# A change to a kernel

A Trainium2 kernel in Tile for eight cores. Each change is traced through the code before it is run; then its result is given, and at the end why.

## The inputs

From the reference program:

~~~python
kernel_name = 'mk_conv_seq_d2_conv_nchw384_70bf76'
~~~

The reference program's inputs, by name, type and shape, before any split over the cores:

~~~text
x: bfloat16 [8, 384, 32, 32]
L0_conv_w_qkv: bfloat16 [1152, 384]
L0_conv_b_qkv: bfloat16 [1152]
L0_conv_w_proj: bfloat16 [384, 384]
L0_conv_b_proj: bfloat16 [384]
L0_conv_g1: bfloat16 [384]
L0_conv_beta1: bfloat16 [384]
L0_conv_g2: bfloat16 [384]
L0_conv_beta2: bfloat16 [384]
L0_conv_w_fc1: bfloat16 [1536, 384]
L0_conv_b_fc1: bfloat16 [1536]
L0_conv_w_fc2: bfloat16 [384, 1536]
L0_conv_b_fc2: bfloat16 [384]
L1_conv_dw_w: bfloat16 [384, 1, 7, 7]
L1_conv_dw_b: bfloat16 [384]
L1_conv_ln_w: bfloat16 [384]
L1_conv_ln_b: bfloat16 [384]
L1_conv_w1: bfloat16 [384, 1536]
L1_conv_b1: bfloat16 [1536]
L1_conv_grn_gamma: bfloat16 [1536]
L1_conv_grn_beta: bfloat16 [1536]
L1_conv_w2: bfloat16 [1536, 384]
L1_conv_b2: bfloat16 [384]
~~~

## The kernel

This version passes the check below.

~~~python
from collections import deque
import concourse.bass as bass
from concourse import mybir
from concourse.libnrt import PhysicalAddress, get_dma_mask_from_physical, logical_to_physical_core_id
from concourse.masks import make_identity
BF = mybir.dt.bfloat16
F32 = mybir.dt.float32
I32 = mybir.dt.int32
ACT = mybir.ActivationFunctionType
OP = mybir.AluOpType
AX = mybir.AxisListType
ENG = mybir.EngineType
C = 384
HID = 1536
NT = 1024
HT = 512
SCALE = 48 ** -0.5
SAFE = 1e25
PW = 38
PR = 40
CHUNKS = ((0, 13), (13, 23), (23, 32))
def input_shard_spec():
    return {"x": (("core_a", "core_b", "hbm"), None, None, None)}
class Filler:
    def __init__(self):
        self.q = deque()
        self.budget = 0.0
        self.last = -100
    def add(self, cost, fn, dl, gap=0):
        self.q.append((cost, fn, dl, gap))
    def _pop(self, now):
        cost, fn, _, _ = self.q.popleft()
        fn()
        self.budget -= cost
        self.last = now
    def force(self, now):
        while any(u[2] <= now for u in self.q):
            self._pop(now)
    def pump(self, now):
        cum, need = 0.0, 0.0
        for cost, _, dl, _ in self.q:
            cum += cost
            need = max(need, cum / max(1, dl - now))
        self.budget = min(self.budget, 0.0) + need
        while self.q and self.budget > 0 and now - self.last >= self.q[0][3]:
            self._pop(now)
    def flush(self):
        while self.q:
            self._pop(0)
def kernel(tc, ins, outs):
    nc = tc.nc
    out = outs[0]
    V, S, G, T, SY = nc.vector, nc.scalar, nc.gpsimd, nc.tensor, nc.sync
    with tc.sbuf_pool(name="const", bufs=1) as cp, tc.sbuf_pool(name="main", bufs=1) as mp, \
            tc.tile_pool(name="dram", bufs=1, space=bass.MemoryType.DRAM) as dp:
        l0bg = tc.sbuf_pool(name="l0b", bufs=1, side="right")
        lb = l0bg.__enter__()
        l0ag = tc.sbuf_pool(name="l0a", bufs=1)
        la = l0ag.__enter__()
        pools = []
        def open_psum(name, **kw):
            g = tc.psum_pool(name=name, bufs=1, reuse_waits="tile")
            pools.append((g, g.__enter__(), kw))
        def close_psum():
            pools.pop()[0].__exit__(None, None, None)
        def mm(dt=F32):
            _, pool, kw = pools[-1]
            return pool.tile([128, 512], dt, name="mm", tag="mm", bufs=kw["mm"])
        open_psum("pa", mm=1)
        pa = pools[-1][1]
        x = mp.tile([128, 3, NT], BF, name="x")
        xin = ins["x"][0].rearrange("(t p) h w -> p t (h w)", p=128)
        stE = cp.tile([128, 128], BF, name="stE")
        V.memset(stE[:], 0.0)
        V.memset(stE[0:4, 48:49], 1.0)
        V.memset(stE[0:4, 112:113], 1.0)
        ones = cp.tile([128, 128], BF, name="ones")
        V.memset(ones[:], 1.0)
        bq = ins["L0_conv_b_qkv"]
        wqkv = la.tile([128, 3, 3 * C], BF, name="wqkv")
        wq_in = ins["L0_conv_w_qkv"]
        for q in range(2):
            SY.dma_start(out=x[:, :, q * 256:(q + 1) * 256], in_=xin[:, :, q * 256:(q + 1) * 256])
        S.dma_start(out=stE[8:11, :], in_=ins["L0_conv_g1"].rearrange("(t p) -> t p", p=128))
        S.dma_start(out=stE[11:14, :], in_=ins["L0_conv_beta1"].rearrange("(t p) -> t p", p=128))
        SY.dma_start_transpose(out=wqkv[:, :, C:2 * C], in_=wq_in[C:2 * C, :])
        SY.dma_start_transpose(out=wqkv[:, :, 0:C], in_=wq_in[0:C, :])
        for (r0, o0) in ((0, C), (4, 0)):
            G.dma_start(out=stE[r0:r0 + 4, :].rearrange("m (e s) -> m e s", s=64)[:, :, 0:48],
                        in_=bq[o0:o0 + C].rearrange("(m e d) -> m e d", e=2, d=48))
        SY.dma_start(out=x[:, :, HT:], in_=xin[:, :, HT:])
        SY.dma_start_transpose(out=wqkv[:, :, 2 * C:3 * C], in_=wq_in[2 * C:3 * C, :])
        S.preload_act_table_set("natural_log_exp_and_others")
        ident = cp.tile([128, 128], BF, name="ident")
        make_identity(nc, ident[:])
        epsc = {}
        for e in (1e-5, 1e-6):
            epsc[e] = cp.tile([128, 1], F32, name=f"eps{len(epsc)}")
            G.memset(epsc[e][:], e)
        wqk = la.tile([128, 3, 8, 2, 64], BF, name="wqk")
        for kt in range(3):
            G.memset(wqk[:, kt, :, :, 48:64], 0.0)
        vt = la.tile([128, 8, 8, 50], BF, name="vt")
        G.memset(vt[:, :, :, 48:50], 1.0)
        identf = cp.tile([128, 128], F32, name="identf")
        V.tensor_copy(out=identf[:], in_=ident[:])
        wproj = lb.tile([128, 3, C], BF, name="wproj")
        wf1 = lb.tile([128, 3, HID], BF, name="wf1")
        wf2 = lb.tile([128, 12, C], BF, name="wf2")
        w1 = cp.tile([128, 3, HID], BF, name="w1")
        w2 = cp.tile([128, 12, C], BF, name="w2")
        SY.dma_start_transpose(out=wproj[:], in_=ins["L0_conv_w_proj"][:, :])
        SY.dma_start_transpose(out=wf1[:], in_=ins["L0_conv_w_fc1"][:, :])
        SY.dma_start_transpose(out=wf2[:], in_=ins["L0_conv_w_fc2"][:, :])
        SY.dma_start(out=w1[:], in_=ins["L1_conv_w1"].rearrange("(t p) d -> p t d", p=128))
        SY.dma_start(out=w2[:], in_=ins["L1_conv_w2"].rearrange("(t p) d -> p t d", p=128))
        wsel = cp.tile([128, 12, 2, 7], BF, name="wsel")
        V.memset(wsel[:], 0.0)
        dw = ins["L1_conv_dw_w"].rearrange("(g c) o kh kw -> c g (o kh) kw", c=32)
        for s in range(4):
            for gy in range(2):
                if s + 4 * gy < 7:
                    SY.dma_start(out=wsel[32 * s:32 * s + 32, :, gy, :], in_=dw[:, :, s + 4 * gy, :])
        names = ["L0_conv_b_proj", "L0_conv_g2", "L0_conv_beta2", "L0_conv_b_fc1", "L0_conv_b_fc2", "L1_conv_dw_b",
                 "L1_conv_ln_w", "L1_conv_ln_b", "L1_conv_b1", "L1_conv_grn_gamma", "L1_conv_grn_beta", "L1_conv_b2"]
        vecin = {n: ins[n] for n in names}
        vecin["b_v"] = bq[2 * C:3 * C]
        names = ["b_v"] + names
        stA = cp.tile([128, 128], BF, name="stA")
        V.memset(stA[:], 0.0)
        col = {}
        r = 0
        for n in names:
            k = vecin[n].shape[0] // 128
            col[n] = r
            r += k
        yp = cp.tile([128, 3, PR, PW], BF, name="yp")
        def late_loads():
            for n in names:
                k = vecin[n].shape[0] // 128
                G.dma_start(out=stA[col[n]:col[n] + k, :], in_=vecin[n].rearrange("(t p) -> t p", p=128))
            G.memset(yp[:], 0.0)
        vecE = cp.tile([128, 32], F32, name="vecE")
        vecs = cp.tile([128, 128], F32, name="vecs")
        def vc(n, i):
            return vecs[:, col[n] + i: col[n] + i + 1]
        mask = cp.tile([128, 32], BF, name="mask")
        wc = cp.tile([128, 12, 14, 32], BF, name="wc")
        gbeta = cp.tile([128, 12], BF, name="gbeta")
        b2p = cp.tile([128, 3], F32, name="b2p")
        def late_vecs():
            tpA = mm(BF)
            T.transpose(tpA[:, 0:128], stA[:], ident[:])
            V.tensor_copy(out=vecs[:], in_=tpA[:, 0:128])
            V.tensor_copy(out=gbeta[:], in_=vecs[:, col["L1_conv_grn_beta"]:col["L1_conv_grn_beta"] + 12])
            G.tensor_tensor(out=mask[:], in0=ident[:, 0:32], in1=ident[:, 32:64], op=OP.add)
            G.tensor_tensor(out=mask[:], in0=mask[:], in1=ident[:, 64:96], op=OP.add)
            G.tensor_tensor(out=mask[:], in0=mask[:], in1=ident[:, 96:128], op=OP.add)
            for g in range(12):
                G.tensor_tensor(out=wc[:, g], in0=mask[:].unsqueeze(1).broadcast_to([128, 14, 32]),
                                in1=wsel[:, g].rearrange("p a b -> p (a b)").unsqueeze(2).broadcast_to([128, 14, 32]),
                                op=OP.mult)
        def emit_b2():
            ps = mm()
            for co in range(3):
                for k in range(12):
                    T.matmul(ps[:, co:co + 1], lhsT=w2[:, k, co * 128:(co + 1) * 128], rhs=gbeta[:, k:k + 1],
                             start=k == 0, stop=k == 11)
            V.tensor_tensor(out=b2p[:], in0=ps[:, 0:3], in1=vecs[:, col["L1_conv_b2"]:col["L1_conv_b2"] + 3], op=OP.add)
        def layernorm(n, src, dst, gcol, bcol, eps, alloc, act_help=False, split=False):
            st = {}
            def sums():
                st["ps"] = ps = alloc()
                for ct in range(3):
                    T.matmul(ps[:, 0:n], lhsT=ones[:], rhs=src(ct), start=ct == 0, stop=ct == 2)
                if not split:
                    cen()
            def cen():
                ps = st["ps"]
                st["xc"] = xc = mp.tile([128, 3, HT], BF, name="xc", tag="ln_xc", bufs=2)
                sq = mp.tile([128, 3, HT], BF, name="sq", tag="ln_sq", bufs=2)
                st["sq"] = sq
                for ct in range(3):
                    V.scalar_tensor_tensor(out=xc[:, ct, 0:n], in0=ps[:, 0:n], scalar=-1.0 / C, in1=src(ct), op0=OP.mult,
                                           op1=OP.add)
                    if act_help:
                        S.activation(out=sq[:, ct, 0:n], in_=xc[:, ct, 0:n], func=ACT.Square)
                    else:
                        V.tensor_tensor(out=sq[:, ct, 0:n], in0=xc[:, ct, 0:n], in1=xc[:, ct, 0:n], op=OP.mult)
            def sqs():
                st["ps2"] = ps2 = alloc()
                for ct in range(3):
                    T.matmul(ps2[:, 0:n], lhsT=ones[:], rhs=st["sq"][:, ct, 0:n], start=ct == 0, stop=ct == 2)
            def fin():
                xc, ps2 = st["xc"], st["ps2"]
                lnv = mp.tile([128, HT], F32, name="lnv", tag="ln_v", bufs=2)
                rs = mp.tile([128, HT], BF, name="rs", tag="ln_r", bufs=2)
                S.activation(out=lnv[:, 0:n], in_=ps2[:, 0:n], func=ACT.Ln, bias=epsc[eps][:], scale=1.0 / C)
                S.activation(out=rs[:, 0:n], in_=lnv[:, 0:n], func=ACT.Exp, scale=-0.5)
                for ct in range(3):
                    V.tensor_tensor(out=xc[:, ct, 0:n], in0=xc[:, ct, 0:n], in1=rs[:, 0:n], op=OP.mult)
                    if act_help and ct == 1:
                        S.activation(out=dst(ct), in_=xc[:, ct, 0:n], func=ACT.Identity, scale=gcol(ct), bias=bcol(ct))
                    else:
                        V.tensor_scalar(out=dst(ct), in0=xc[:, ct, 0:n], scalar1=gcol(ct), scalar2=bcol(ct), op0=OP.mult,
                                        op1=OP.add)
            return (sums, cen, sqs, fin) if split else (sums, sqs, fin)
        xn = mp.tile([128, 3, NT], BF, name="xn")
        qk = la.tile([128, 8, NT], BF, name="qk")
        h = lb.tile([128, 12, HT], BF, name="h")
        ot = lb.tile([128, 3, NT], BF, name="ot")
        otok = la.tile([128, 4, C], BF, name="otok")
        db = mp.tile([128, 2, 2, 4, 2, 4], F32, name="db")
        sl = [slice(0, HT), slice(HT, NT)]
        ordered = tc.manual_schedule(engines={ENG.PE, ENG.Activation, ENG.Pool})
        ordered.__enter__()
        wt = mm()
        def warm(n):
            for _ in range(n):
                T.matmul(wt[:].rearrange("p (a b) -> p a b", b=128), lhsT=ones[:],
                         rhs=ones[:].unsqueeze(1).broadcast_to([128, 4, 128]), start=True, stop=True)
        def al0():
            return pa.tile([128, 2, HT], F32, name="s", tag="s", bufs=3)[:, 0]
        def alo():
            return pa.tile([128, 512], F32, name="o", tag="o", bufs=1)
        def ln1(t, n, alloc, help_, split=False):
            return layernorm(n, lambda ct: x[:, ct, t:t + n], lambda ct: xn[:, ct, t:t + n],
                             lambda ct: vecE[:, 8 + ct:9 + ct], lambda ct: vecE[:, 11 + ct:12 + ct], 1e-5, alloc, help_, split)
        def wqk_copy(m, eng):
            o0 = 96 * m
            for kt in range(3):
                eng(out=wqk[:, kt, m, :, 0:48], in_=wqkv[:, kt, o0:o0 + 96].rearrange("p (e d) -> p e d", d=48))
        la1, lb1, lc1 = ln1(0, 256, al0, True), ln1(256, 256, al0, True), ln1(HT, HT, alo, False, True)
        warm(5)
        la1[0]()
        lb1[0]()
        warm(2)
        la1[1]()
        lb1[1]()
        tpE = pa.tile([128, 2, HT], BF, name="s", tag="s", bufs=3)
        T.transpose(tpE[:, 0, 0:128], stE[:], ident[:])
        V.tensor_copy(out=vecE[:], in_=tpE[:, 0, 0:32])
        dve_order = tc.manual_schedule(engines={ENG.DVE})
        lc1[0]()
        dve_order.__enter__()
        la1[2]()
        lb1[2]()
        for m in (4, 0, 5, 1, 6, 2, 7, 3):
            wqk_copy(m, G.tensor_copy)
        late_loads()
        warm(5)
        def qk_part(m, t, n, alloc=mm):
            ps = alloc()
            for kt in range(3):
                T.matmul(ps[:, 0:n], lhsT=wqk[:, kt, m].rearrange("p e d -> p (e d)"), rhs=xn[:, kt, t:t + n], start=kt == 0,
                         stop=kt == 2)
            bcol = (m - 4) if m >= 4 else 4 + m
            V.tensor_scalar(out=qk[:, m, t:t + n], in0=ps[:, 0:n], scalar1=vecE[:, bcol:bcol + 1], scalar2=None, op0=OP.add)
        def qk_unit(m, f):
            qk_part(m, f * HT, HT)
        def v_unit(t):
            ps = mm()
            for kt in range(3):
                T.matmul(ps[:, 0:C], lhsT=xn[:, kt, t * 128:(t + 1) * 128], rhs=wqkv[:, kt, 2 * C:3 * C],
                         start=kt == 0, stop=kt == 2)
            V.tensor_copy(out=vt[:, t, :, 0:48], in_=ps[:, 0:C].rearrange("p (h d) -> p h d", h=8))
        qk_part(4, 0, 256, al0)
        warm(3)
        qk_part(4, 256, 256, al0)
        warm(2)
        qk_unit(0, 0)
        lc1[1]()
        dve_order.__exit__(None, None, None)
        def fallback(qb):
            with tc.For_i(0, 4, hint_engines=()) as p:
                kc = la.tile([128, NT], BF, name="kc", tag="kc", bufs=1)
                qc = la.tile([128, HT], BF, name="qc", tag="qc", bufs=1)
                vcur = la.tile([128, 8, 2, 50], BF, name="vcur", tag="vcur", bufs=1)
                V.tensor_copy(out=kc[:], in_=qk[:, bass.ds(p + 4, 1), :].rearrange("p o n -> p (o n)"))
                V.tensor_copy(out=qc[:], in_=qk[:, bass.ds(p, 1), sl[qb]].rearrange("p o n -> p (o n)"))
                V.tensor_copy(out=vcur[:], in_=vt[:, :, bass.ds(p * 2, 2), :])
                rm = la.tile([128, 8], F32, name="rm", tag="rm", bufs=1)
                for e in range(2):
                    hp = slice(64 * e, 64 * e + 48)
                    for t in range(4):
                        two = la.tile([128, 2], F32, name="two", tag="two", bufs=2)
                        for kh in range(2):
                            ps = mm()
                            T.matmul(ps[:], lhsT=qc[hp, t * 128:(t + 1) * 128], rhs=kc[hp, sl[kh]], start=True, stop=True)
                            V.tensor_reduce(out=two[:, kh:kh + 1], in_=ps[:], axis=AX.X, op=OP.max)
                        V.tensor_reduce(out=rm[:, e * 4 + t:e * 4 + t + 1], in_=two[:], axis=AX.X, op=OP.max, negate=True)
                ps = mm()
                T.transpose(ps[0:8, 0:128], rm[:], identf[:])
                rmT = la.tile([8, 128], BF, name="rmT", tag="rmT", bufs=1)
                V.tensor_copy(out=rmT[:], in_=ps[0:8, 0:128])
                for e in range(2):
                    SY.dma_start(out=qc[64 * e + 48:64 * e + 49, :].rearrange("o (t q) -> o t q", t=4),
                                 in_=rmT[4 * e:4 * e + 4, :])
                for e in range(2):
                    hp = slice(64 * e, 64 * e + 49)
                    Pf = la.tile([128, 8, HT], BF, name="Pf", tag="Pf", bufs=1)
                    for kt in range(8):
                        ps = mm()
                        T.matmul(ps[:], lhsT=kc[hp, kt * 128:(kt + 1) * 128], rhs=qc[hp, :], start=True, stop=True)
                        S.activation(out=Pf[:, kt], in_=ps[:], func=ACT.Exp, scale=SCALE)
                    o = mm()
                    ov = o[:].rearrange("p (q d) -> p q d", d=128)
                    for q in range(4):
                        for kt in range(8):
                            T.matmul(ov[:, q, 0:49], lhsT=Pf[:, kt, q * 128:(q + 1) * 128],
                                     rhs=vcur[:, kt, e, 0:49],
                                     start=kt == 0, stop=kt == 7)
                    rf = la.tile([128, 4, 1], F32, name="rf", tag="rf", bufs=2)
                    V.reciprocal(out=rf[:], in_=ov[:, :, 48:49])
                    V.tensor_tensor(out=otok[:, :, bass.ds(p * 96 + e * 48, 48)], in0=ov[:, :, 0:48],
                                    in1=rf[:].broadcast_to([128, 4, 48]), op=OP.mult)
        def av_groups(qb, p, P):
            o = pa.tile([128, 2, 4, 64], F32, name="o", tag="o", bufs=1)
            for e in range(2):
                for q in range(4):
                    for kt in range(8):
                        T.matmul(o[:, e, q, 0:49], lhsT=P[:, kt, e, q * 128:(q + 1) * 128],
                                 rhs=vt[:, kt, 2 * p + e, 0:49], start=kt == 0, stop=kt == 7)
                    if e == 0 or q < 3:
                        yield
            V.tensor_copy(out=db[:, qb, 0, p], in_=o[:, :, :, 48])
            V.reciprocal(out=db[:, qb, 1, p], in_=db[:, qb, 0, p])
            for e in range(2):
                V.tensor_tensor(out=otok[:, :, p * 96 + e * 48:p * 96 + e * 48 + 48], in0=o[:, e, :, 0:48],
                                in1=db[:, qb, 1, p, e].unsqueeze(2).broadcast_to([128, 4, 48]), op=OP.mult)
        def flag_max(qb):
            dm = mp.tile([128, 1], F32, name=f"dm{qb}")
            V.tensor_reduce(out=dm[:], in_=db[:, qb].rearrange("p k a e q -> p (k a e q)"), axis=AX.X, op=OP.max)
            return dm
        def flag_calc(qb, dm):
            nT = mm()
            T.transpose(nT[0:1, 0:128], dm[:], identf[:])
            nm2 = mp.tile([1, 1], F32, name=f"nm{qb}")
            V.tensor_reduce(out=nm2[:], in_=nT[0:1, 0:128], axis=AX.X, op=OP.max)
            flag = mp.tile([1, 1], I32, name=f"flag{qb}")
            V.tensor_scalar(out=flag[:], in0=nm2[:], scalar1=SAFE, scalar2=None, op0=OP.is_gt)
            return flag
        def guard(qb, flag):
            fv = nc.values_load(flag[0:1, 0:1], engines=[ENG.PE, ENG.Activation, ENG.DVE, ENG.SP, ENG.Pool], min_val=0, max_val=1,
                                skip_runtime_bounds_check_because="a comparison result")
            with tc.If(fv != 0):
                fallback(qb)
        def o_transpose(qb, ct):
            tp = mm(BF)
            for q in range(4):
                T.transpose(tp[:, q * 128:(q + 1) * 128], otok[:, q, ct * 128:(ct + 1) * 128], ident[:])
            V.tensor_scalar(out=ot[:, ct, sl[qb]], in0=tp[:], scalar1=vc("b_v", ct), scalar2=None, op0=OP.add)
        def proj(f, co):
            ps = mm()
            for kt in range(3):
                T.matmul(ps[:], lhsT=wproj[:, kt, co * 128:(co + 1) * 128], rhs=ot[:, kt, sl[f]], start=kt == 0, stop=kt == 2)
            V.scalar_tensor_tensor(out=x[:, co, sl[f]], in0=ps[:], scalar=vc("L0_conv_b_proj", co), in1=x[:, co, sl[f]],
                                   op0=OP.add, op1=OP.add)
        def fc1(f, m, alloc):
            ps = alloc()
            for kt in range(3):
                T.matmul(ps[:], lhsT=wf1[:, kt, m * 128:(m + 1) * 128], rhs=xn[:, kt, sl[f]], start=kt == 0, stop=kt == 2)
            return ps
        def fc1_pre(m, alloc=mm):
            ps = fc1(0, m, alloc)
            V.tensor_scalar(out=h[:, m], in0=ps[:], scalar1=vc("L0_conv_b_fc1", m), scalar2=None, op0=OP.add)
        def fc2(f, co):
            ps = mm()
            for k in range(12):
                T.matmul(ps[:], lhsT=wf2[:, k, co * 128:(co + 1) * 128], rhs=h[:, k], start=k == 0, stop=k == 11)
            V.scalar_tensor_tensor(out=yp[:, co, 3 + 16 * f:19 + 16 * f, 3:35],
                                   in0=ps[:].rearrange("p (r w) -> p r w", w=32), scalar=vc("L0_conv_b_fc2", co),
                                   in1=x[:, co, sl[f]].rearrange("p (r w) -> p r w", w=32), op0=OP.add, op1=OP.add)
        def ln2(f, alloc):
            return layernorm(HT, lambda ct: x[:, ct, sl[f]], lambda ct: xn[:, ct, sl[f]],
                             lambda ct: vc("L0_conv_g2", ct), lambda ct: vc("L0_conv_beta2", ct), 1e-5, alloc)
        fl = Filler()
        fl.add(0.8, lambda: qk_unit(5, 0), 3)
        fl.add(0.8, lambda: qk_unit(1, 0), 4)
        fl.add(0.8, lc1[2], 4)
        fl.add(0.0, lc1[3], 4)
        for t in range(4):
            fl.add(0.6, lambda t=t: v_unit(t), 8, 1)
        fl.add(0.8, lambda: qk_unit(4, 1), 8)
        fl.add(0.8, lambda: qk_unit(5, 1), 12)
        for t in range(4, 8):
            fl.add(0.6, lambda t=t: v_unit(t), 12)
        for p in range(2, 4):
            fl.add(0.8, lambda p=p: qk_unit(4 + p, 0), 8 * p)
            fl.add(0.8, lambda p=p: qk_unit(p, 0), 8 * p)
            fl.add(0.8, lambda p=p: qk_unit(4 + p, 1), 8 * p + 4)
        fl.add(0.3, late_vecs, 26)
        for p in range(4):
            fl.add(0.8, lambda p=p: qk_unit(p, 1), 32 + 2 * p)
        slots = [(s, kt) for k0 in (0, 4) for s in (0, 1) for kt in range(k0, k0 + 4)]
        slots += [(s, kt) for s in range(2, 8) for kt in range(8)]
        avs = {12 + i: (0, 2) for i in range(4)}
        for s in range(1, 7):
            for i in range(1, 8):
                avs[8 * (s + 1) + i] = (s, 2 if i == 4 else 1)
        for i in range(1, 8):
            avs[32 + i] = (3, 2 if i < 5 else 0)
        Ps, avg = {}, {}
        for now2 in range(0, 64, 2):
            sts = []
            fl.force(now2 + 1)
            for now in (now2, now2 + 1):
                st, kt = slots[now]
                qb, p = st // 4, st % 4
                if st not in Ps:
                    Ps[st] = la.tile([128, 8, 2, HT], BF, name="P", tag="P", bufs=2)
                    avg[st] = av_groups(qb, p, Ps[st])
                s = pa.tile([128, 2, HT], F32, name="s", tag="s", bufs=3)
                sts.append(s)
                for e in range(2):
                    T.matmul(s[:, e], lhsT=qk[64 * e:64 * e + 48, 4 + p, kt * 128:(kt + 1) * 128],
                             rhs=qk[64 * e:64 * e + 48, p, sl[qb]], start=True, stop=True)
            for now, s in zip((now2, now2 + 1), sts):
                S.activation(out=Ps[slots[now][0]][:, slots[now][1]], in_=s[:], func=ACT.Exp, scale=SCALE)
            fl.pump(now2)
            for now in (now2, now2 + 1):
                if now in avs:
                    for _ in range(avs[now][1]):
                        next(avg[avs[now][0]], None)
            fl.pump(now2 + 1)
            now = now2
            if now == 36:
                dm = flag_max(0)
            if now == 38:
                flag0 = flag_calc(0, dm)
            if now == 42:
                guard(0, flag0)
                for ct in range(3):
                    fl.add(0.3, lambda ct=ct: o_transpose(0, ct), 44)
                for co in range(3):
                    fl.add(0.8, lambda co=co: proj(0, co), 47, 1 if co == 0 else 0)
                a, b, c = ln2(0, mm)
                fl.add(0.8, a, 49, 1)
                fl.add(0.8, b, 52, 3)
                fl.add(0.0, c, 53, 1)
                for m in range(6):
                    fl.add(0.8, lambda m=m: fc1_pre(m), 64, 3 if m == 0 else 0)
        fl.flush()
        def fc1_gelu(f, m, alloc):
            ps = fc1(f, m, alloc)
            S.activation(out=h[:, m], in_=ps[:], func=ACT.Gelu, bias=vc("L0_conv_b_fc1", m))
        fc1_pre(6, mm)
        for _ in avg[7]:
            pass
        dm = flag_max(1)
        close_psum()
        open_psum("pb", mm=8)
        fc1_pre(7, mm)
        fc1_pre(8, mm)
        flag1 = flag_calc(1, dm)
        for m in range(9, 12):
            fc1_pre(m, mm)
        guard(1, flag1)
        S.preload_act_table_set("gelu_and_others")
        for i in range(4):
            S.activation(out=h[:, 3 * i:3 * i + 3], in_=h[:, 3 * i:3 * i + 3], func=ACT.Gelu)
        S.preload_act_table_set("natural_log_exp_and_others")
        for ct in range(3):
            o_transpose(1, ct)
        for co in range(3):
            proj(1, co)
        a, b, c = ln2(1, mm)
        a()
        fc2(0, 0)
        b()
        c()
        S.preload_act_table_set("gelu_and_others")
        fc2(0, 1)
        fc2(0, 2)
        D = dp.tile([C, PR * PW], BF, name="ypd")
        Dw = D[:].rearrange("(t p) n -> p t n", p=128)
        Dr = D[:].rearrange("(g c) n -> c g n", c=32)
        def ypd_write(co, r0, r1):
            SY.dma_start(out=Dw[:, co, r0 * PW:r1 * PW], in_=yp[:, co, r0:r1].rearrange("p r w -> p (r w)"))
        l0ag.__exit__(None, None, None)
        l1ag = tc.sbuf_pool(name="l1a", bufs=1)
        qa = l1ag.__enter__()
        ccA = qa.tile([128, 12, 17 * PW], BF, name="ccA")
        ccB = qa.tile([128, 12, 23 * PW], BF, name="ccB")
        G.memset(ccA[96:128, :, 16 * PW:17 * PW], 0.0)
        for co in range(3):
            ypd_write(co, 0, 19)
        for s in range(4):
            nr = 17 if s < 3 else 16
            SY.dma_start(out=ccA[32 * s:32 * s + 32, :, 0:nr * PW], in_=Dr[:, :, s * PW:(s + nr) * PW])
        for m in range(12):
            fc1_gelu(1, m, mm)
        for co in range(3):
            fc2(1, co)
            ypd_write(co, 19, PR)
        for (c0, c1) in ((13, 27), (27, 36)):
            for s in range(4):
                SY.dma_start(out=ccB[32 * s:32 * s + 32, :, (c0 - 13) * PW:(c1 - 13) * PW],
                             in_=Dr[:, :, (c0 + s) * PW:(c1 + s) * PW])
        z = qa.tile([128, 3, NT], BF, name="z")
        y1 = qa.tile([128, 12, NT], BF, name="y1")
        gss = mp.tile([128, 12, 3], F32, name="gss")
        def conv(ci, ct):
            r0, r1 = CHUNKS[ci]
            n = (r1 - r0) * 32
            src, base = (ccA, 0) if ci == 0 else (ccB, 13)
            ps = mm()
            for gi in range(14):
                gy, dx = gi // 7, gi % 7
                for j in range(4):
                    sv = src[:, ct * 4 + j, :].rearrange("p (r w) -> p r w", w=PW)
                    a0 = r0 - base + 4 * gy
                    T.matmul(ps[32 * j:32 * j + 32, 0:n], lhsT=wc[:, ct * 4 + j, gi, :],
                             rhs=sv[:, a0:a0 + r1 - r0, dx:dx + 32],
                             start=gi == 0, stop=gi == 13, tile_position=(0, 32 * j))
            V.tensor_scalar(out=z[:, ct, r0 * 32:r1 * 32], in0=ps[:, 0:n], scalar1=vc("L1_conv_dw_b", ct), scalar2=None, op0=OP.add)
        def ln3(ci):
            r0, r1 = CHUNKS[ci]
            t = slice(r0 * 32, r1 * 32)
            return layernorm((r1 - r0) * 32, lambda ct: z[:, ct, t], lambda ct: xn[:, ct, t],
                             lambda ct: vc("L1_conv_ln_w", ct), lambda ct: vc("L1_conv_ln_b", ct), 1e-6, mm)
        def w1_mm(ci, m):
            r0, r1 = CHUNKS[ci]
            n = (r1 - r0) * 32
            ps = mm()
            for kt in range(3):
                T.matmul(ps[:, 0:n], lhsT=w1[:, kt, m * 128:(m + 1) * 128], rhs=xn[:, kt, r0 * 32:r1 * 32], start=kt == 0, stop=kt == 2)
            return ps
        def w1_act(ci, m, ps):
            r0, r1 = CHUNKS[ci]
            n = (r1 - r0) * 32
            S.activation(out=y1[:, m, r0 * 32:r1 * 32], in_=ps[:, 0:n], func=ACT.Gelu, bias=vc("L1_conv_b1", m))
            junk = mp.tile([128, HT], BF, name="junk", tag="junk", bufs=3)
            ys, acc = y1[:, m, r0 * 32:r1 * 32], gss[:, m, ci:ci + 1]
            if ci < 2 and m % 3 == 1:
                jp = mp.tile([128, HT], BF, name="junkp", tag="junkp", bufs=2)
                G.tensor_tensor(out=jp[:, 0:n], in0=ys, in1=ys, op=OP.mult)
                V.tensor_scalar(out=junk[:, 0:n], in0=jp[:, 0:n], scalar1=1.0, scalar2=0.0, op0=OP.mult, op1=OP.add, accum_out=acc)
            else:
                V.scalar_tensor_tensor(out=junk[:, 0:n], in0=ys, scalar=1.0, in1=ys, op0=OP.mult, op1=OP.mult, accum_out=acc)
        lnA, lnB, lnC = ln3(0), ln3(1), ln3(2)
        for ct in range(3):
            conv(0, ct)
        S.preload_act_table_set("natural_log_exp_and_others")
        conv(1, 0)
        lnA[0]()
        conv(1, 1)
        lnA[1]()
        lnA[2]()
        conv(1, 2)
        conv(2, 0)
        lnB[0]()
        conv(2, 1)
        lnB[1]()
        lnB[2]()
        conv(2, 2)
        pend = [(m, w1_mm(0, m)) for m in range(2)]
        lnC[0]()
        pend += [(m, w1_mm(0, m)) for m in range(2, 5)]
        lnC[1]()
        lnC[2]()
        S.preload_act_table_set("gelu_and_others")
        for (m, ps) in pend:
            w1_act(0, m, ps)
        for m in range(5, 12):
            w1_act(0, m, w1_mm(0, m))
        for ci in (1, 2):
            for m in range(12):
                w1_act(ci, m, w1_mm(ci, m))
        emit_b2()
        gs = mp.tile([128, 12], F32, name="gs")
        V.tensor_reduce(out=gs[:], in_=gss[:], axis=AX.X, op=OP.add)
        gx = mp.tile([128, 12], F32, name="gx")
        gsum = mp.tile([128, 1], F32, name="gsum")
        S.preload_act_table_set("sqrt_and_others")
        S.activation(out=gx[:], in_=gs[:], func=ACT.Sqrt, accum_out=gsum[:])
        onesf = cp.tile([128, 128], F32, name="onesf")
        G.memset(onesf[:], 1.0 / HID)
        ps = mm()
        T.matmul(ps[:, 0:1], lhsT=onesf[:], rhs=gsum[:], start=True, stop=True)
        gd = mp.tile([128, 1], F32, name="gd")
        V.tensor_scalar(out=gd[:], in0=ps[:, 0:1], scalar1=1e-6, scalar2=None, op0=OP.add)
        V.reciprocal(out=gd[:], in_=gd[:])
        gsc = mp.tile([128, 12], F32, name="gsc")
        V.scalar_tensor_tensor(out=gsc[:], in0=gx[:], scalar=gd[:], in1=vecs[:, col["L1_conv_grn_gamma"]:col["L1_conv_grn_gamma"] + 12],
                               op0=OP.mult, op1=OP.mult)
        V.tensor_scalar(out=gsc[:], in0=gsc[:], scalar1=1.0, scalar2=None, op0=OP.add)
        for k in range(12):
            if k % 3 == 2:
                S.mul(out=w2[:, k], in_=w2[:, k], mul=gsc[:, k:k + 1])
            else:
                V.tensor_scalar(out=w2[:, k], in0=w2[:, k], scalar1=gsc[:, k:k + 1], scalar2=None, op0=OP.mult)
        ordered.__exit__(None, None, None)
        l0bg.__exit__(None, None, None)
        l1bg = tc.sbuf_pool(name="l1b", bufs=1, side="right")
        qp = l1bg.__enter__()
        recv = qp.tile([128, 6, 7, HT], BF, name="recv")
        ob = qp.tile([128, 6, HT], BF, name="ob")
        def chip_pa(arm, rank):
            node = arm.pa.node_id
            lg = arm.logical - arm.logical % 8 + rank
            return PhysicalAddress.from_phys(logical_to_physical_core_id(lg, node, trn_type="TRN2"), node)
        pieces = [(0, 0, 256), (0, 256, 256)] + [(i, 0, HT) for i in range(1, 6)]
        with tc.collective(replica_groups=[list(range(8))], shared_outs=[recv[:]], sems=len(pieces)) as cl:
            for pi, (i, off, n) in enumerate(pieces):
                hf, co = i // 3, i % 3
                t0 = hf * HT + off
                r0, nr = t0 // 32, n // 32
                ps = mm()
                for k in range(12):
                    T.matmul(ps[:, 0:n], lhsT=w2[:, k, co * 128:(co + 1) * 128], rhs=y1[:, k, t0:t0 + n], start=k == 0, stop=k == 11)
                V.scalar_tensor_tensor(out=ob[:, i, off:off + n].rearrange("p (r w) -> p r w", w=32),
                                       in0=ps[:, 0:n].rearrange("p (r w) -> p r w", w=32), scalar=b2p[:, co:co + 1],
                                       in1=yp[:, co, 3 + r0:3 + r0 + nr, 3:35], op0=OP.add, op1=OP.add)
                ov = out[:, co * 128:(co + 1) * 128, r0:r0 + nr, :].rearrange("b p h w -> p b (h w)")
                for arm in tc.SwitchCoreId([ENG.Pool, ENG.SP]):
                    rk = arm.logical % 8
                    pa0 = chip_pa(arm, 0)
                    if rk:
                        cl.remote_dma(recv[:, i, rk - 1, off:off + n], ob[:, i, off:off + n], remote_sem=cl.sems[pi], pid=pa0.pnc,
                                      routing_id=pa0.rid, dma_engine_mask=get_dma_mask_from_physical(arm.pa.phys, pa0.phys))
                    else:
                        if pi == 0:
                            cl.wait_entry_barrier(synchronizes=[recv[:]])
                        tot = 0
                        for q in range(1, 8):
                            tot += bin(get_dma_mask_from_physical(chip_pa(arm, q).phys, pa0.phys)).count("1")
                        SY.dma_start(out=ov[:, 0:1], in_=ob[:, i:i + 1, off:off + n])
                        cl.wait_inc(cl.sems[pi], tot, acquire=[recv[:, i, :, off:off + n]])
                        SY.dma_start(out=ov[:, 1:8], in_=recv[:, i, :, off:off + n])
        l1bg.__exit__(None, None, None)
        l1ag.__exit__(None, None, None)
        close_psum()
~~~

## The check

Each version is built for the chip and then run in the instruction-level simulator with its race detector on. The run must end, and the outputs must be finite and agree with the reference within bounds. A version can fail by a data race, a semaphore race, a deadlock, NaN or inf, wrong values, a read of memory that it has not written, or a refusal by the build. The simulator fills memory that was never written with NaN and refuses most reads of bytes that still belong to an earlier tile. Tile gives a tile its slot at its first write; tiles of one tag take their slots in the order in which the code first writes them, while other ready work may be reordered; a deadlock over slots is found when the kernel is built.

## Change 1, to the kernel above

~~~diff
--- before.py
+++ after.py
@@ -36,13 +36,14 @@
     def force(self, now):
         while any(u[2] <= now for u in self.q):
             self._pop(now)
-    def pump(self, now):
+    def pump(self, now, most):
         cum, need = 0.0, 0.0
         for cost, _, dl, _ in self.q:
             cum += cost
             need = max(need, cum / max(1, dl - now))
         self.budget = min(self.budget, 0.0) + need
-        while self.q and self.budget > 0 and now - self.last >= self.q[0][3]:
+        while self.q and self.budget > 0 and most > 0 and now - self.last >= self.q[0][3]:
+            most -= self.q[0][0] > 0
             self._pop(now)
     def flush(self):
         while self.q:
@@ -191,12 +192,15 @@
                 st["ps2"] = ps2 = alloc()
                 for ct in range(3):
                     T.matmul(ps2[:, 0:n], lhsT=ones[:], rhs=st["sq"][:, ct, 0:n], start=ct == 0, stop=ct == 2)
-            def fin():
-                xc, ps2 = st["xc"], st["ps2"]
-                lnv = mp.tile([128, HT], F32, name="lnv", tag="ln_v", bufs=2)
+            def rstd():
+                ps2 = st["ps2"]
+                lnv = mp.tile([128, HT], F32, name="lnv", tag="ln_v", bufs=1)
                 rs = mp.tile([128, HT], BF, name="rs", tag="ln_r", bufs=2)
                 S.activation(out=lnv[:, 0:n], in_=ps2[:, 0:n], func=ACT.Ln, bias=epsc[eps][:], scale=1.0 / C)
                 S.activation(out=rs[:, 0:n], in_=lnv[:, 0:n], func=ACT.Exp, scale=-0.5)
+                st["rs"] = rs
+            def apply():
+                xc, rs = st["xc"], st["rs"]
                 for ct in range(3):
                     V.tensor_tensor(out=xc[:, ct, 0:n], in0=xc[:, ct, 0:n], in1=rs[:, 0:n], op=OP.mult)
                     if act_help and ct == 1:
@@ -204,7 +208,10 @@
                     else:
                         V.tensor_scalar(out=dst(ct), in0=xc[:, ct, 0:n], scalar1=gcol(ct), scalar2=bcol(ct), op0=OP.mult,
                                         op1=OP.add)
-            return (sums, cen, sqs, fin) if split else (sums, sqs, fin)
+            def fin():
+                rstd()
+                apply()
+            return (sums, cen, sqs, fin, rstd, apply) if split else (sums, sqs, fin)
         xn = mp.tile([128, 3, NT], BF, name="xn")
         qk = la.tile([128, 8, NT], BF, name="qk")
         h = lb.tile([128, 12, HT], BF, name="h")
@@ -230,25 +237,29 @@
             o0 = 96 * m
             for kt in range(3):
                 eng(out=wqk[:, kt, m, :, 0:48], in_=wqkv[:, kt, o0:o0 + 96].rearrange("p (e d) -> p e d", d=48))
-        la1, lb1, lc1 = ln1(0, 256, al0, True), ln1(256, 256, al0, True), ln1(HT, HT, alo, False, True)
+        la1, lb1, lc1 = ln1(0, 256, al0, True, True), ln1(256, 256, al0, True, True), ln1(HT, HT, alo, False, True)
         warm(5)
         la1[0]()
+        la1[1]()
         lb1[0]()
+        lb1[1]()
         warm(2)
-        la1[1]()
-        lb1[1]()
+        la1[2]()
+        lb1[2]()
         tpE = pa.tile([128, 2, HT], BF, name="s", tag="s", bufs=3)
         T.transpose(tpE[:, 0, 0:128], stE[:], ident[:])
+        la1[4]()
         V.tensor_copy(out=vecE[:], in_=tpE[:, 0, 0:32])
+        lb1[4]()
         dve_order = tc.manual_schedule(engines={ENG.DVE})
         lc1[0]()
         dve_order.__enter__()
-        la1[2]()
-        lb1[2]()
+        la1[5]()
+        lb1[5]()
         for m in (4, 0, 5, 1, 6, 2, 7, 3):
             wqk_copy(m, G.tensor_copy)
         late_loads()
-        warm(5)
+        warm(6)
         def qk_part(m, t, n, alloc=mm):
             ps = alloc()
             for kt in range(3):
@@ -259,15 +270,13 @@
         def qk_unit(m, f):
             qk_part(m, f * HT, HT)
         def v_unit(t):
-            ps = mm()
+            ps = alo()
             for kt in range(3):
                 T.matmul(ps[:, 0:C], lhsT=xn[:, kt, t * 128:(t + 1) * 128], rhs=wqkv[:, kt, 2 * C:3 * C],
                          start=kt == 0, stop=kt == 2)
             V.tensor_copy(out=vt[:, t, :, 0:48], in_=ps[:, 0:C].rearrange("p (h d) -> p h d", h=8))
         qk_part(4, 0, 256, al0)
-        warm(3)
         qk_part(4, 256, 256, al0)
-        warm(2)
         qk_unit(0, 0)
         lc1[1]()
         dve_order.__exit__(None, None, None)
@@ -298,18 +307,19 @@
                                  in_=rmT[4 * e:4 * e + 4, :])
                 for e in range(2):
                     hp = slice(64 * e, 64 * e + 49)
-                    Pf = la.tile([128, 8, HT], BF, name="Pf", tag="Pf", bufs=1)
-                    for kt in range(8):
-                        ps = mm()
-                        T.matmul(ps[:], lhsT=kc[hp, kt * 128:(kt + 1) * 128], rhs=qc[hp, :], start=True, stop=True)
-                        S.activation(out=Pf[:, kt], in_=ps[:], func=ACT.Exp, scale=SCALE)
-                    o = mm()
+                    o = alo() if qb == 0 else mm()
                     ov = o[:].rearrange("p (q d) -> p q d", d=128)
-                    for q in range(4):
+                    for qh in range(2):
+                        Pf = la.tile([128, 8, 256], BF, name="Pf", tag="Pf", bufs=1)
                         for kt in range(8):
-                            T.matmul(ov[:, q, 0:49], lhsT=Pf[:, kt, q * 128:(q + 1) * 128],
-                                     rhs=vcur[:, kt, e, 0:49],
-                                     start=kt == 0, stop=kt == 7)
+                            ps = mm()
+                            T.matmul(ps[:, 0:256], lhsT=kc[hp, kt * 128:(kt + 1) * 128], rhs=qc[hp, qh * 256:(qh + 1) * 256],
+                                     start=True, stop=True)
+                            S.activation(out=Pf[:, kt], in_=ps[:, 0:256], func=ACT.Exp, scale=SCALE)
+                        for q in range(2):
+                            for kt in range(8):
+                                T.matmul(ov[:, 2 * qh + q, 0:49], lhsT=Pf[:, kt, q * 128:(q + 1) * 128],
+                                         rhs=vcur[:, kt, e, 0:49], start=kt == 0, stop=kt == 7)
                     rf = la.tile([128, 4, 1], F32, name="rf", tag="rf", bufs=2)
                     V.reciprocal(out=rf[:], in_=ov[:, :, 48:49])
                     V.tensor_tensor(out=otok[:, :, bass.ds(p * 96 + e * 48, 48)], in0=ov[:, :, 0:48],
@@ -379,51 +389,51 @@
         fl.add(0.8, lambda: qk_unit(1, 0), 4)
         fl.add(0.8, lc1[2], 4)
         fl.add(0.0, lc1[3], 4)
-        for t in range(4):
-            fl.add(0.6, lambda t=t: v_unit(t), 8, 1)
+        fl.add(0.6, lambda: v_unit(0), 6, 1)
+        fl.add(0.6, lambda: v_unit(1), 6)
         fl.add(0.8, lambda: qk_unit(4, 1), 8)
+        fl.add(0.6, lambda: v_unit(2), 10)
         fl.add(0.8, lambda: qk_unit(5, 1), 12)
-        for t in range(4, 8):
-            fl.add(0.6, lambda t=t: v_unit(t), 12)
-        for p in range(2, 4):
-            fl.add(0.8, lambda p=p: qk_unit(4 + p, 0), 8 * p)
-            fl.add(0.8, lambda p=p: qk_unit(p, 0), 8 * p)
-            fl.add(0.8, lambda p=p: qk_unit(4 + p, 1), 8 * p + 4)
-        fl.add(0.3, late_vecs, 26)
+        fl.add(0.6, lambda: v_unit(3), 14)
+        fl.add(0.6, lambda: v_unit(4), 14)
+        fl.add(0.8, lambda: qk_unit(6, 0), 16)
+        fl.add(0.6, lambda: v_unit(5), 16)
+        fl.add(0.8, lambda: qk_unit(2, 0), 16)
+        fl.add(0.6, lambda: v_unit(6), 18)
+        fl.add(0.6, lambda: v_unit(7), 18)
+        fl.add(0.8, lambda: qk_unit(6, 1), 20)
+        fl.add(0.8, lambda: qk_unit(7, 0), 24)
+        fl.add(0.8, lambda: qk_unit(3, 0), 24)
+        fl.add(0.3, late_vecs, 28)
+        fl.add(0.8, lambda: qk_unit(7, 1), 28)
         for p in range(4):
-            fl.add(0.8, lambda p=p: qk_unit(p, 1), 32 + 2 * p)
+            fl.add(0.8, lambda p=p: qk_unit(p, 1), 32 + 3 * p)
         slots = [(s, kt) for k0 in (0, 4) for s in (0, 1) for kt in range(k0, k0 + 4)]
         slots += [(s, kt) for s in range(2, 8) for kt in range(8)]
-        avs = {12 + i: (0, 2) for i in range(4)}
-        for s in range(1, 7):
-            for i in range(1, 8):
-                avs[8 * (s + 1) + i] = (s, 2 if i == 4 else 1)
-        for i in range(1, 8):
-            avs[32 + i] = (3, 2 if i < 5 else 0)
+        av_at = [a + i // 2 for a in (18, 23, 28, 33) for i in range(8)] + [a + (i * 7) // 8 for a in (43, 51) for i in range(8)]
+        av_at += [59 + i // 2 for i in range(8)]
+        avs = {}
+        for i, at in enumerate(av_at):
+            avs.setdefault(at, []).append(i // 8)
         Ps, avg = {}, {}
-        for now2 in range(0, 64, 2):
+        for now in range(0, 64, 2):
             sts = []
-            fl.force(now2 + 1)
-            for now in (now2, now2 + 1):
-                st, kt = slots[now]
+            fl.force(now + 1)
+            for st, kt in slots[now:now + 2]:
                 qb, p = st // 4, st % 4
                 if st not in Ps:
-                    Ps[st] = la.tile([128, 8, 2, HT], BF, name="P", tag="P", bufs=2)
+                    Ps[st] = la.tile([128, 8, 2, HT], BF, name="P", tag="P", bufs=3)
                     avg[st] = av_groups(qb, p, Ps[st])
                 s = pa.tile([128, 2, HT], F32, name="s", tag="s", bufs=3)
                 sts.append(s)
                 for e in range(2):
                     T.matmul(s[:, e], lhsT=qk[64 * e:64 * e + 48, 4 + p, kt * 128:(kt + 1) * 128],
                              rhs=qk[64 * e:64 * e + 48, p, sl[qb]], start=True, stop=True)
-            for now, s in zip((now2, now2 + 1), sts):
-                S.activation(out=Ps[slots[now][0]][:, slots[now][1]], in_=s[:], func=ACT.Exp, scale=SCALE)
-            fl.pump(now2)
-            for now in (now2, now2 + 1):
-                if now in avs:
-                    for _ in range(avs[now][1]):
-                        next(avg[avs[now][0]], None)
-            fl.pump(now2 + 1)
-            now = now2
+            for (st, kt), s in zip(slots[now:now + 2], sts):
+                S.activation(out=Ps[st][:, kt], in_=s[:], func=ACT.Exp, scale=SCALE)
+            fl.pump(now + 1, 2 if now < 18 else 1)
+            for a in avs.get(now, []) + avs.get(now + 1, []):
+                next(avg[a], None)
             if now == 36:
                 dm = flag_max(0)
             if now == 38:
@@ -431,29 +441,27 @@
             if now == 42:
                 guard(0, flag0)
                 for ct in range(3):
-                    fl.add(0.3, lambda ct=ct: o_transpose(0, ct), 44)
+                    fl.add(0.3, lambda ct=ct: o_transpose(0, ct), 48 + ct)
                 for co in range(3):
-                    fl.add(0.8, lambda co=co: proj(0, co), 47, 1 if co == 0 else 0)
+                    fl.add(0.8, lambda co=co: proj(0, co), 54)
                 a, b, c = ln2(0, mm)
-                fl.add(0.8, a, 49, 1)
-                fl.add(0.8, b, 52, 3)
-                fl.add(0.0, c, 53, 1)
-                for m in range(6):
-                    fl.add(0.8, lambda m=m: fc1_pre(m), 64, 3 if m == 0 else 0)
+                fl.add(0.8, a, 56, 1)
+                fl.add(0.8, b, 60, 3)
+                fl.add(0.0, c, 62, 1)
         fl.flush()
         def fc1_gelu(f, m, alloc):
             ps = fc1(f, m, alloc)
             S.activation(out=h[:, m], in_=ps[:], func=ACT.Gelu, bias=vc("L0_conv_b_fc1", m))
-        fc1_pre(6, mm)
+        fc1_pre(0, mm)
         for _ in avg[7]:
             pass
         dm = flag_max(1)
         close_psum()
         open_psum("pb", mm=8)
-        fc1_pre(7, mm)
-        fc1_pre(8, mm)
+        for m in range(1, 6):
+            fc1_pre(m, mm)
         flag1 = flag_calc(1, dm)
-        for m in range(9, 12):
+        for m in range(6, 12):
             fc1_pre(m, mm)
         guard(1, flag1)
         S.preload_act_table_set("gelu_and_others")
@@ -530,7 +538,7 @@
             r0, r1 = CHUNKS[ci]
             n = (r1 - r0) * 32
             S.activation(out=y1[:, m, r0 * 32:r1 * 32], in_=ps[:, 0:n], func=ACT.Gelu, bias=vc("L1_conv_b1", m))
-            junk = mp.tile([128, HT], BF, name="junk", tag="junk", bufs=3)
+            junk = mp.tile([128, HT], BF, name="junk", tag="junk", bufs=2)
             ys, acc = y1[:, m, r0 * 32:r1 * 32], gss[:, m, ci:ci + 1]
             if ci < 2 and m % 3 == 1:
                 jp = mp.tile([128, HT], BF, name="junkp", tag="junkp", bufs=2)
~~~

### Trace

1. Inventory, in diff order.
- `pump` gains `most`, a cap on pops with cost above zero.
- `fin` splits into `rstd` and `apply`; tag `ln_v` drops to 1 buffer.
- `la1`/`lb1` become split, with order sums, cen, sqs, rstd, apply; the warm-up matmul counts change.
- `v_unit` moves from tag `mm` to tag `o` (`alo`, bufs=1).
- `fallback` takes `o` from `alo()` when `qb == 0`, and `Pf` becomes [128, 8, 256], filled in two halves.
- Filler deadlines are rewritten; `avs` is rebuilt from `av_at`; tag `P` goes from 2 to 3 buffers.
- `fc1_pre(0..5)` leaves the loop; `junk` goes from 3 to 2.

2. PSUM budget of pool `pa`. `mm` has 1 bank, `s` has 3 tiles of 4096 bytes (6 banks) and `o` has 1 bank. That makes 8 of 8, unchanged.

3. Early layernorm on tag `s`. The `la1` sums take slot 0 and the `lb1` sums slot 1. `la1[2]` takes slot 2. `lb1[2]` takes slot 0, after `la1[1]` has been written in the code as its last reader. `tpE` takes slot 1 after `lb1[1]`. All of these readers precede the reuse, so nothing blocks. Indices [4] and [5] of the returned tuple are `rstd` and `apply`. `apply` reads `st["rs"]`, which `rstd` sets first, and `vecE` is written before `la1[5]`. With `ln_v` at one slot, `lb1`'s Ln waits for `la1`'s Exp, which is earlier on ScalarE. `ln_r` with 2 slots holds `la1` and `lb1`; `lc1[3]` comes after both applies. The third `xc`, in `lc1[1]`, also comes after them.

4. Do the filler pops meet their readers? Slots 8 to 11 need key block 4 and up of `qk[:,4]`. `qk_unit(4, 1)` has deadline 8, so it is popped at the latest by `fl.force(9)` at now=8, before the score matmuls. `qk_unit(5, 1)` at 12, (6,0) and (2,0) at 16, (6,1) at 20, (7,0) and (3,0) at 24, and (7,1) at 28 match slots 12, 16, 20, 24 and 28. Queries of the second half are due at 32, 35, 38 and 41, for use at 32, 40, 48 and 56. `lc1[3]` stands before every unit that reads the upper half of `xn`. These are in time.

5. `v_unit` on tag `o`. `lc1`'s two tiles finish before `v_unit(0)` in queue order. The last, `v_unit(7)`, has deadline 18, so `force(19)` pops it before the first `next(avg[0])` of iteration 18. No `v_unit` falls inside an open attention tile, and `vt` is complete before it is read.

6. `avs` by hand. `av_groups` yields 7 times, so 8 calls finish a group.
- Group 0: 18,18,19,19,20,20,21,21.
- Group 1: 23 to 26. Group 2: 28 to 31. Group 3: 33 to 36.
- Group 4: 43 + (7i)//8 gives 43,43,44,45,46,47,48,49.
- Group 5: 51 to 57. Group 6: 59 to 62.
Groups never overlap each other. `flag_max(0)` at 36 comes after the list of iteration 36, which finishes group 3.

7. `P` with 3 slots. P3 is first written at slot 24, with group 0 done at 21. P4 at 32 has group 1 done at 26. P5 at 40 has group 2 done at 31. P6 at 48 has group 3 done at 36. P7 at 56 has group 4 done at 49. No cycle arises here.

8. `otok` reuse. Group 4 writes columns 0 to 95 in iteration 48. `force(49)` of that iteration has already popped `o_transpose(0, 0)` (deadline 48) and (0, 1) (49). Columns 256 to 383, read by ct=2, are first touched by group 6, in iteration 62. The old data is read in time.

9. Guard of half 0. At now=42 the loop runs `for a in avs.get(now, []) + avs.get(now + 1, [])`. `avs.get(42)` is empty and `avs.get(43)` is [4, 4]. So `next(avg[4])` runs twice, and this stands before `if now == 42: guard(0, flag0)`. The first call executes `o = pa.tile([128, 2, 4, 64], F32, name="o", tag="o", bufs=1)` and 8 matmuls into it; the second adds q=1. The tile is then open: its remaining matmuls and its readers (`V.tensor_copy(out=db...)` and the two `V.tensor_tensor`) are issued in iterations 44 to 48.

10. What does the fallback need? `o = alo() if qb == 0 else mm()` with qb=0 asks for tag `o`, bufs=1, the very slot that group 4 holds. The first matmul into `ov` must wait for the release of group 4's tile. That release needs group 4's six remaining q-groups on TensorE. PE is under `tc.manual_schedule(engines={ENG.PE, ...})`, so those matmuls stay behind the `If` block in order, and an `If` block is a unit that outside instructions cannot enter. The fallback matmul waits for the release, and the release waits for matmuls behind it: a cycle.

11. Could the flag being 0 at run time save it? The slot is assigned when the kernel is built, whatever branch is taken, so the cycle exists in the schedule. Could the open tile be absent? Only if group 4 started at 44 or later; the table says 43, and pairs are consumed in the even iteration. Before the change, group 4 was also open there (index 41), but the fallback used `mm()`, whose one slot was free between uses. The collision is new.

12. Second guard: qb=1 uses `mm()` with 8 slots in `pb`, after `avg[7]` is drained, so `o` held across the `ps` tiles is harmless. `Pf` with bufs=1 has its second half wait for the q matmuls of the first, which are earlier in order.

13. SBUF bytes per partition. `const` is about 41,540 and `main` about 33,700. `l0b` is 2304+9216+9216+12288+6144 = 39,168. `l0a` is 6912+6144+6400+16384+3072+49152+2048+1024+1600+4096 plus about 420, which is 97,250. The total is near 211,660 against about 208 KiB, as the Trainium skill's SBUF page gives the usable size. It fits, narrowly, with padding somewhat uncertain.

14. The tail: `fc1_pre(0..11)` all run before the Gelu over `h`, and `xn` of half 0 is final after `c` (deadline 62, then `flush`). `junk` with 2 slots only adds waits.

15. Weighing. The slot cycle on tag `o` between the half-open group 4 and `fallback(0)` is certain on every schedule, because PE order is fixed. The narrow space total is the only rival and appears to close. The forecast is a deadlock over slots, found at build.

Verdict before the run: it deadlocks (chance of passing: 7 in 100).

### Result

The version deadlocked.

~~~text
concourse.bass_interp.DeadlockException: Deadlock detected!
Tile o_1038 (needed by I-953, BassTileConditionalBlock from kernel.py::356) is waiting for a slot of tag 'o' (without tag= or offset=, a tile's tag is its name) of pool 'pa' (bufs=1); all of that tag's slots are held by o_929.
If the tiles on a line above must be live at the same time, raise bufs= for their tag or give some of them another tag.
Core 0, ins I-1211, InstMatmult from kernel.py::430 deadlocked waiting for instruction I-953, BassTileConditionalBlock from kernel.py::356 to start in instruction I-1211
Core 0, ins I-1212, InstMatmult from kernel.py::430 deadlocked waiting for instruction I-1211, InstMatmult from kernel.py::430 to start in instruction I-1212
Core 0, ins I-1214, InstMatmult from kernel.py::430 deadlocked waiting for instruction I-1212, InstMatmult from kernel.py::430 to start in instruction I-1214
Core 0, ins I-1216, InstActivation from kernel.py::433 deadlocked waiting for instruction I-1212, InstMatmult from kernel.py::430 to complete in instruction I-1216
Core 0, ins I-1216, InstActivation from kernel.py::433 deadlocked waiting for instruction I-1211, InstMatmult from kernel.py::430 to complete in instruction I-1216
Core 0, ins I-1216, InstActivation from kernel.py::433 deadlocked waiting for instruction I-953, BassTileConditionalBlock from kernel.py::356 to start in instruction I-1216
Core 0, ins I-1217, InstActivation from kernel.py::433 deadlocked waiting for instruction
~~~

## Trying a fix

Steps 9 and 10 found it: o_929 is likely the tile of group 4, and o_1038, needed by conditional block I-953, the one that `fallback(0)` takes from the same one-buffer tag 'o'. Group 4 has to open after `guard(0, flag0)`; index 44 supplies that.

~~~diff
--- before.py
+++ after.py
@@ -411,5 +411,5 @@
         slots = [(s, kt) for k0 in (0, 4) for s in (0, 1) for kt in range(k0, k0 + 4)]
         slots += [(s, kt) for s in range(2, 8) for kt in range(8)]
-        av_at = [a + i // 2 for a in (18, 23, 28, 33) for i in range(8)] + [a + (i * 7) // 8 for a in (43, 51) for i in range(8)]
+        av_at = [a + i // 2 for a in (18, 23, 28, 33) for i in range(8)] + [a + (i * 7) // 8 for a in (44, 51) for i in range(8)]
         av_at += [59 + i // 2 for i in range(8)]
         avs = {}
~~~

Iteration 42 now issues no attention call, so tag 'o' is free from group 3 in iteration 36 until the guard. Group 4 runs at 44 to 50 and ends before group 5 at 51 and before the last `P` tile at 56. The remaining risks are the narrow SBUF total of step 13 and a second fault behind the first; both weigh little. Chance of passing: 88 in 100.

The patched version passed the check.

The run confirms that group 4 can open at index 44 with tag 'o' free at the guard, and that the SBUF total fits. It does not show the branch of `fallback(0)` taken, and the patched version was not run on a chip. The patch cures the fault; it gives up two attention calls ahead of the guard in iteration 42. Moving the guard ahead of that iteration's attention calls is another place to mend.

## Why change 1 failed

The deciding rule comes from Tile's slot assignment when the kernel is built: a conditional block that takes a one-slot tag needs the tag's open tile to be releasable by work ordered ahead of the block. Before the change, the fallback's `o = mm()` protected these lines, because the open attention tile was on another tag.

On a chip. The build stops while the instructions are being ordered, so no program exists and nothing reaches a chip.

The trace in hindsight. The forecast was right, and by the real cause. Step 9 decided it, by reading indices 42 and 43 inside the iteration that also runs the guard; step 10 closed the cycle through PE order. Recounted and holding: groups 4, 5 and 6 in step 6, the six remaining q-groups in step 10, and the 39,168 bytes of `l0b`.

The patched version keeps every line of the change but the one with group 4's start, so its pass bears on the doubts about `P` with three buffers, `v_unit` on tag `o`, the `otok` reuse and the narrow space total, whose padding step 13 left uncertain. Group 4 now writes `otok` in iteration 50, after the three transposes with deadlines 48, 49 and 50. The taken branch of `fallback` is not shown to have been executed by any run.

To carry over. When code inside a conditional block is moved to a tag with one slot, list which tile of that tag is still open where the block is issued, counting every index that the enclosing iteration consumes before the block. If the open tile's remaining matmuls or readers are ordered behind the block, the build deadlocks whatever the flag's value. The same holds for a tag with more slots when open tiles hold all of them.
